# A change to a kernel

A Trainium2 kernel in raw Bass for eight cores. Each change is traced through the code before it is run; then its result is given, and at the end why.

## The inputs

From the reference program:

~~~python
kernel_name = 'mk_adaln_d1_jaxref_2048_075c8a'
~~~

The reference program's inputs, by name, type and shape, before any split over the cores:

~~~text
L0_attn_x: float32 [4, 2048, 2048]
L0_attn_wq: float32 [2048, 2048]
L0_attn_wk: float32 [2048, 2048]
L0_attn_wv: float32 [2048, 2048]
L0_attn_wo: float32 [2048, 2048]
L0_ffn_w1: float32 [8192, 2048]
L0_ffn_w2: float32 [8192, 2048]
L0_ffn_w3: float32 [2048, 8192]
L0_c: float32 [4, 2048]
L0_wmod: float32 [2048, 12288]
~~~

## The kernel

This version passes the check below. Parts that the changes do not touch are left out, as marked.

~~~python
import math
from contextlib import ExitStack
import numpy as np
import concourse.bass as bass
import concourse.mybir as mybir
from concourse.bass_utils import run_bass_kernel_spmd
F32 = mybir.dt.float32
BF16 = mybir.dt.bfloat16
AF = mybir.ActivationFunctionType
ALU = mybir.AluOpType
AX = mybir.AxisListType
B, T, D, NH, HD = 4, 2048, 2048, 16, 128
DFF = 8192
NKC = D // 128
NFC = DFF // 128
OWN = 1024
NTT = OWN // 128
SCALE_S = 1.0 / math.sqrt(HD)
MAGIC = 12582912.0
MODV = (2, 4, 3, 5)
TWO_PI = 2.0 * math.pi
CW1 = float(np.float32(TWO_PI))
CW2 = float(np.float32(np.float64(TWO_PI) - np.float64(np.float32(TWO_PI))))
CW3 = float(np.float64(TWO_PI) - np.float64(np.float32(TWO_PI)) - np.float64(CW2))
R2PI = float(np.float32(1.0 / TWO_PI))
PI_HALF = float(np.float32(math.pi / 2))
PI_HALF_LO = float(np.float64(math.pi / 2) - np.float64(np.float32(math.pi / 2)))
PI_F = float(np.float32(math.pi))
NU = NH * NTT
def unit_items(u):
    h, i = u // 8, u % 8
    if h < 12:
        g = h // 4 + 1
        p = [("K", h + 1, t) for t in range(4)] + [("Q", h + 1, t) for t in range(2)]
        p += [("V", g, 4 * (h % 4) + t) for t in range(4)]
        place = {0: (0, 1), 1: (2, "a"), 2: (3, "m0"), 3: (4, "a"),
                 4: (5, 6), 5: (7, "a"), 6: (8, "m1"), 7: (9, "a")}[i]
    elif h < 15:
        p = [("K", h + 1, t) for t in range(4)] + [("Q", h + 1, t) for t in range(2)]
        place = {0: (0, None), 1: (1, "a"), 2: (2, "m0"), 3: (None, "a"),
                 4: (3, None), 5: (4, "a"), 6: (5, "m1"), 7: (None, "a")}[i]
    else:
        p = []
        place = {0: (None, None), 1: (None, "a"), 2: ("m0", None), 3: (None, "a"),
                 4: (None, None), 5: (None, "a"), 6: ("m1", None), 7: (None, "a")}[i]
    out = []
    for w in place:
        if w is None or (w == "a" and u < 3):
            out.append(None)
        elif w == "a":
            out.append(("AV", (u - 3) // 2, 0))
        elif w == "m0" or w == "m1":
            out.append(("M", 2 * h + (w == "m1"), 0))
        else:
            out.append(p[w])
    return out
ITEMS = []
for tg in range(4):
    ITEMS.append(("K", 0, tg))
    if tg < 2:
        ITEMS.append(("Q", 0, tg))
    ITEMS += [("V", 0, 4 * tg + t) for t in range(4)]
for u in range(NU):
    ITEMS += [it for it in unit_items(u) if it]
ITEMS.append(("AV", 63, 0))
INDEX = {it: n for n, it in enumerate(ITEMS)}
FREED = []
for n, it in enumerate(ITEMS):
    FREED.append(n // 2 + 1)
DONE = {it: n + 1 for it, n in INDEX.items()}
ROPE_ORDER = [n for n, it in enumerate(ITEMS) if it[0] in "KQ"]
ROPED = {ITEMS[n]: m for m, n in enumerate(ROPE_ORDER)}
PIECES = [("k", 0), ("q", 0)]
for h in range(NH):
    if h < 15:
        PIECES += [("k", h + 1), ("q", h + 1)]
    PIECES += [("m", 4 * h + j) for j in range(4)]
PIECE = {pc: n for n, pc in enumerate(PIECES)}
def piece_item(n):
    kind, i = PIECES[n]
    return {"k": ("K", i, 3), "q": ("Q", i, 1), "m": ("M", i // 2, 0)}[kind]
def piece_done(n):
    return DONE[piece_item(n)]
UNIT_OF = {it: u for u in range(NU) for it in unit_items(u) if it}
PIECES_AT = {u: [n for n in range(5, len(PIECES))
                 if UNIT_OF.get(piece_item(n - 5), -1) + 1 == u] for u in range(NU)}
ABS_AT = [range(9 * u // 4, min(256, 9 * (u + 1) // 4)) for u in range(NU)]
ON_DVE = [n % 9 in (1, 4, 7) for n in range(256)]
ABS_CNT = [sum(1 for m in range(n + 1) if ON_DVE[m] == ON_DVE[n]) for n in range(256)]
NABS_D = sum(ON_DVE)
NABS = 256 - NABS_D
def build(nc):
    x_d = nc.dram_tensor("x", [T, D], F32, kind="ExternalInput").ap()
    cvec_d = nc.dram_tensor("cvec", [128, NKC], F32, kind="ExternalInput").ap()
    pos_d = nc.dram_tensor("pos", [1, T], F32, kind="ExternalInput").ap()
    wmc_d = nc.dram_tensor("wmc", [8, 128, NKC, 512], F32, kind="ExternalInput").ap()
    wmr_d = nc.dram_tensor("wmr", [D, 4 * D], F32, kind="ExternalInput").ap()
    wq_d = nc.dram_tensor("wq", [NH, 128, NKC, 128], F32, kind="ExternalInput").ap()
    wk_d = nc.dram_tensor("wk", [NH, 128, NKC, 128], F32, kind="ExternalInput").ap()
    wv_d = nc.dram_tensor("wv", [4, 128, NKC, 512], F32, kind="ExternalInput").ap()
    wo_d = nc.dram_tensor("wo", [4, 128, NKC, 512], F32, kind="ExternalInput").ap()
    w1_d = nc.dram_tensor("w1", [NFC, 128, NKC * 128], F32, kind="ExternalInput").ap()
    w2_d = nc.dram_tensor("w2", [NFC, 128, NKC * 128], F32, kind="ExternalInput").ap()
    w3_d = nc.dram_tensor("w3", [4 * 16, 128, 4 * 512], F32, kind="ExternalInput").ap()
    out_d = nc.dram_tensor("out", [OWN, D], F32, kind="ExternalOutput").ap()
    y_d = nc.dram_tensor("yspill", [NH, 128, OWN], BF16, kind="Internal").ap()
    x2_d = nc.dram_tensor("x2spill", [OWN, D], F32, kind="Internal").ap()
    row_d = nc.dram_tensor("modrow", [4, D], F32, kind="Internal").ap()
# ... lines 109 to 112 left out
    base = (nc.sbuf_base + 31) & ~31
    def sb(name, shape, dtype, kb):
        return nc.alloc_sbuf_tensor_at(name, shape, dtype, offset=base + int(kb * 1024)).ap()
    idf = sb("idf", [128, 128], F32, 0)
# ... lines 117 to 127 left out
    nm = sb("nm", [128, 8], F32, 4.28125)
    lsum = sb("lsum", [128, 8], F32, 4.3125)
# ... lines 130 to 142 left out
    pex = sb("pex", [128, 2 * 2048], BF16, 149)
# ... lines 144 to 191 left out
    PA = nc.alloc_psum_tensor("PA", [128, 2048], F32).ap()
    PB = nc.alloc_psum_tensor("PB", [128, 1024], F32).ap()
    PC = nc.alloc_psum_tensor("PC", [128, 1024], F32).ap()
    stack = ExitStack()
    def sem(name):
        return stack.enter_context(nc.semaphore(name))
    def sems(name, n):
        return [sem("%s%d" % (name, i)) for i in range(n)]
# ... lines 200 to 209 left out
    p_rot, p_kq, v_abs = sem("p_rot"), sem("p_kq"), sem("v_abs")
    v_max, v_bias, v_gate = sem("v_max"), sem("v_bias"), sem("v_gate")
    v_rec, v_norm, v_tc, v_row = sem("v_rec"), sem("v_norm"), sem("v_tc"), sem("v_row")
# ... lines 213 to 219 left out
    a_rope, a_silu, a_std, a_ln, a_exp = (
        sem("a_rope"), sem("a_silu"), sem("a_std"), sem("a_ln"), sem("a_exp"))
# ... lines 222 to 225 left out
    pe_mod, pe_ln, pe_g, pe_s, pe_t = (
        sem("pe_mod"), sem("pe_ln"), sem("pe_g"), sem("pe_s"), sem("pe_t"))
# ... lines 228 to 230 left out
    def part(t, i, n):
        return t[:, i * n:(i + 1) * n]
    G = [part(PC, 0, 512), part(PC, 1, 512)]
    TB = [part(PB, 0, 512).bitcast(BF16), part(PB, 1, 512).bitcast(BF16)]
    LNB = [part(PA, i, 512).bitcast(BF16) for i in range(4)] + TB
# ... lines 236 to 240 left out
    ACC = [part(PA, i, 512) for i in range(4)] + [part(PB, i, 512) for i in range(2)] + G
# ... lines 242 to 245 left out
    LAST_PROJ = DONE[("Q", 15, 1)]
    mxt, amx, ainv, s3, dd, ms, rs3, m3 = [part(tok8, i, 8) for i in range(8)]
    def freed_for(items):
        need = [0, 0]
        for it in items:
            n = INDEX[it]
            need[n % 2] = max(need[n % 2], FREED[n])
        return need
    def chunk(n):
        return flat[n // 128][(n % 128) * 131072:(n % 128 + 1) * 131072].rearrange(
            "(p n) -> p n", p=128)
    def ring_of(tau, hf):
        if tau >= 128:
            return 380 + 2 * (tau - 128) + hf
        return 3 * tau + hf - 4 if tau >= 2 else tau
    def weights(tau, hf):
        return part(wld0, 2 * tau + hf, 1024) if tau < 2 else part(wld, ring_of(tau, hf) % 4, 1024)
    RING = [(tau, 2) for tau in range(2)]
    RING += [(tau, hf) for tau in range(2, 128) for hf in range(3)]
    RING += [(tau, hf) for tau in range(128, 192) for hf in range(2)]
    def sync_program(e):
# ... lines 267 to 281 left out
        def load_abs(n):
            e.dma_start(out=part(absr, n % 4, 1024), in_=chunk(n)).then_inc(abs_ld[n % 4], 16)
# ... lines 284 to 287 left out
        for u in range(NU):
            for n in ABS_AT[u]:
                if n + 4 < 256:
                    e.wait_ge(v_abs if ON_DVE[n] else a_abs, ABS_CNT[n])
                    load_abs(n + 4)
            p = (u - 4) // 2
# ... lines 294 to 304 left out
            if u == 122:
                e.wait_ge(v_norm, 121)
                e.wait_ge(row_st, 64 * 3)
                e.dma_start(out=gab[:, :],
                            in_=row_d[0:1, :].broadcast_to((128, D))).then_inc(ga_ld, 16)
            if u in (118, 120, 124):
# ... lines 311 to 314 left out
                e.dma_start(out=ysb[:, h0 * OWN:h1 * OWN].rearrange("p (h t) -> p h t", h=h1 - h0),
                            in_=y_d[h0:h1, :, :].rearrange("h p t -> p h t")).then_inc(y_ld, 16)
        e.wait_ge(pe_g, DONE[("AV", 63, 0)])
        e.dma_start(out=part(xres, 0, 2048), in_=x_d[0:128, :]).then_inc(xr_ld[0], 16)
        e.wait_ge(a_abs, NABS)
# ... lines 320 to 338 left out
        def slot_free(n):
            m = n - 4
            if m < 0:
                e.wait_ge(v_h2, 2 * NTT)
            elif RING[m][1] == 2:
                e.wait_ge(a_abs, NABS + RING[m][0] + 1)
            else:
                e.wait_ge(v_t, 2 * RING[m][0] + RING[m][1] + 1)
        def load_tile(tau):
            src = (w1_d, w2_d)[tau % 2][tau // 2] if tau < 128 else w3_d[tau - 128]
            for hf in range(2 if tau >= 2 else 0):
                n = ring_of(tau, hf)
                slot_free(n)
                e.dma_start(out=part(wld, n % 4, 1024),
                            in_=part(src, hf, 1024)).then_inc(w_ld[n % 4], 16)
            if tau < 128:
                n = ring_of(tau, 2)
                slot_free(n)
                e.dma_start(out=part(wld, n % 4, 1024),
                            in_=chunk(256 + tau)).then_inc(w_ld[n % 4], 16)
        for tau in range(128):
            load_tile(tau)
        def load_x2(m):
            dgq, tt = m // 8, m % 8
            e.dma_start(out=xo[tt][:, :],
                        in_=x2_d[tt * 128:(tt + 1) * 128, dgq * 512:(dgq + 1) * 512]).then_inc(
                x2_ld[tt], 16)
        def store_out(m):
            dgq, tt = m // 8, m % 8
            e.wait_ge(v_out, m + 1)
            e.dma_start(out=out_d[tt * 128:(tt + 1) * 128, dgq * 512:(dgq + 1) * 512],
                        in_=xo[tt][:, :]).then_inc(out_st[tt], 16)
# ... lines 371 to 392 left out
    def gpsimd_program(e):
        def load_mod(m):
            if m >= 4:
                e.wait_ge(pe_mod, m - 3)
            e.dma_start(out=part(mring, m % 4, NKC * 512),
                        in_=wmc_d[m].rearrange("p k n -> p (k n)")).then_inc(mod_ld[m % 4], 16)
        def load_piece(n):
            kind, i = PIECES[n]
            if n >= 5:
                e.wait_ge(pe_g, piece_done(n - 5))
            if kind == "m":
                v, kc = MODV[i // 16] - 2, i % 16
                src = wmr_d[kc * 128:(kc + 1) * 128, v * D:(v + 1) * D]
            else:
                src = (wk_d if kind == "k" else wq_d)[i].rearrange("p k n -> p (k n)")
            e.dma_start(out=part(wrg, n % 5, 2048), in_=src).then_inc(wr_ld[n % 5], 16)
        def load_wv(g, q):
            if g:
                e.wait_ge(pe_g, DONE[("V", g - 1, 15)])
            e.dma_start(out=part(wvb, q, 2048),
                        in_=wv_d[g][:, 4 * q:4 * q + 4, :].rearrange("p k n -> p (k n)")).then_inc(
                wv_ld[q], 16)
        def load_wo(c, q):
            e.dma_start(out=part(wob[c], q, 2048),
                        in_=wo_d[c][:, 4 * q:4 * q + 4, :].rearrange("p k n -> p (k n)")).then_inc(
                wo_ld[c], 16)
        def rotate(kind, h, t):
# ... lines 420 to 425 left out
            if m:
                e.wait_ge(p_kq, m)
            e.tensor_tensor(out=rt2[0:32, :], in0=src[32:64, :], in1=sinT[32:64, cs],
                            op=ALU.mult).then_inc(p_rot)
# ... lines 430 to 436 left out
            e.tensor_tensor(out=dst[0:64, cs], in0=src[0:64, :], in1=rt2[:, :],
                            op=ALU.add).then_inc(p_kq)
        for m in range(7):
            load_mod(m)
# ... lines 441 to 451 left out
        for u in range(NU):
# ... lines 453 to 458 left out
            if 98 <= u < 114 and u % 2 == 0:
                e.wait_ge(pe_g, DONE[("AV", 47, 0)])
                load_wo((u - 98) // 8, (u - 98) // 2 % 4)
            elif 118 <= u < 126:
# ... lines 463 to 470 left out
        for f in range(NFC):
# ... lines 472 to 474 left out
            e.tensor_tensor(out=sqacc[:, :], in0=sqacc[:, :], in1=ubuf[:, :],
                            op=ALU.add).then_inc(p_sq)
    def vector_program(e):
        e.memset(cst[:, 0:1], 1e-5)
# ... lines 479 to 494 left out
        for q in range(4):
# ... lines 496 to 501 left out
            e.tensor_scalar(out=rn[:, :], in0=ra[:, :], scalar1=R2PI, scalar2=MAGIC,
                            op0=ALU.mult, op1=ALU.add).then_inc(v_rope)
            e.wait_ge(v_rope, n + 2)
            e.tensor_scalar_add(out=rn[:, :], in0=rn[:, :], scalar1=-MAGIC).then_inc(v_rope)
# ... lines 506 to 508 left out
            e.scalar_tensor_tensor(out=rr[:, :], in0=rn[:, :], scalar=-CW1, in1=ra[:, :],
                                   op0=ALU.mult, op1=ALU.add).then_inc(v_rope)
            for i, cw in enumerate((CW2, CW3)):
                e.wait_ge(v_rope, n + 4 + i)
                e.scalar_tensor_tensor(out=rr[:, :], in0=rn[:, :], scalar=-cw, in1=rr[:, :],
                                       op0=ALU.mult, op1=ALU.add).then_inc(v_rope)
            e.wait_ge(v_rope, n + 6)
            if tb == 0:
# ... lines 517 to 519 left out
            else:
                e.tensor_scalar(out=ra[:, :], in0=rr[:, :], scalar1=-PI_F, scalar2=CW1,
                                op0=ALU.is_lt, op1=ALU.mult).then_inc(v_rope)
                e.wait_ge(v_rope, n + 7)
                e.tensor_tensor(out=rr[:, :], in0=rr[:, :], in1=ra[:, :], op=ALU.add).then_inc(v_rope)
            e.wait_ge(v_rope, n + 8)
            e.tensor_scalar(out=ra[:, :], in0=rr[:, :], scalar1=PI_F, scalar2=-CW1,
                            op0=ALU.is_gt, op1=ALU.mult).then_inc(v_rope)
            e.wait_ge(v_rope, n + 9)
            e.tensor_tensor(out=rr[:, :], in0=rr[:, :], in1=ra[:, :], op=ALU.add).then_inc(v_rope)
            e.wait_ge(v_rope, n + 10)
            e.tensor_scalar(out=rr[:, :], in0=rr[:, :], scalar1=-PI_F, scalar2=PI_F,
                            op0=ALU.max, op1=ALU.min).then_inc(v_rope)
        def ln_evict(m):
            tg, kp = m // 8, m % 8
            e.wait_ge(pe_ln, m + 1)
            for kc in (2 * kp, 2 * kp + 1):
                e.tensor_scalar(out=h_sb[:, kc * T + tg * 512:kc * T + (tg + 1) * 512],
                                in0=part(LNB[m % 6], kc % 2, 512), scalar1=modc[:, kc:kc + 1],
                                scalar2=modc[:, 16 + kc:17 + kc], op0=ALU.mult,
                                op1=ALU.add).then_inc(v_ln)
        def ln_stats(t):
            q = t % 4
            if t >= 4 and t % 2 == 0:
                e.wait_ge(v_ag, t - 2)
            e.wait_ge(x_ld[q], 16 * (t // 4 + 1))
            for c in range(4):
                i = e.bn_stats(out=st4[:, q * 24 + c * 6:q * 24 + (c + 1) * 6],
                               in_=xrg[:, q * 2048 + c * 512:q * 2048 + (c + 1) * 512])
            i.then_inc(v_bn)
        def ln_means(p):
            if p >= 2:
                e.wait_ge(v_rs, 2 * p - 2)
                e.wait_ge(a_std, p - 1)
            e.wait_ge(v_bn, 2 * p + 2)
            for q in (2 * p % 4, 2 * p % 4 + 1):
                e.bn_aggr(out=mv4[:, 2 * q:2 * q + 2], in_=part(st4, q, 24)).then_inc(v_ag)
        def ln_scales(p):
            q = 2 * p % 4
            e.wait_ge(a_std, p + 1)
            if p >= 2:
                e.wait_ge(v_xh, 2 * p - 2)
            e.reciprocal(out=ln4[:, 4 + q:6 + q], in_=ln4[:, q:q + 2]).then_inc(v_rs)
            e.wait_ge(v_rs, 2 * p + 1)
            e.scalar_tensor_tensor(out=ln4[:, 8 + q:10 + q],
                                   in0=mv4.rearrange("p (q t) -> p q t", t=2)[:, q:q + 2, 0],
                                   scalar=-1.0, in1=ln4[:, 4 + q:6 + q], op0=ALU.mult,
                                   op1=ALU.mult).then_inc(v_rs)
            e.wait_ge(v_rs, 2 * p + 2)
        def ln_apply(t):
            q = t % 4
            if t >= 6:
                e.wait_ge(pe_ln, 8 * ((t - 6) // 4 + 1))
            e.tensor_scalar(out=xh[t % 6], in0=part(xrg, q, 2048), scalar1=ln4[:, 4 + q:5 + q],
                            scalar2=ln4[:, 8 + q:9 + q], op0=ALU.mult, op1=ALU.add).then_inc(v_xh)
        def ln_pair(p):
            ln_stats(2 * p)
            ln_stats(2 * p + 1)
            ln_means(p)
            ln_scales(p)
            ln_apply(2 * p)
            ln_apply(2 * p + 1)
# ... lines 582 to 584 left out
        e.tensor_reduce(out=modc[:, :], in_=G[0][:, 0:64].rearrange("p (n t) -> p n t", t=2),
                        axis=AX.X, op=ALU.add).then_inc(v_ca)
        e.wait_ge(v_ca, 1)
        e.tensor_scalar_add(out=modc[:, 0:16], in0=modc[:, 0:16], scalar1=1.0).then_inc(v_ca)
# ... lines 589 to 597 left out
        def add_row(i):
# ... lines 599 to 607 left out
            e.tensor_tensor(out=modacc[:, :], in0=G[n % 2], in1=modacc[:, :],
                            op=ALU.add).then_inc(g_free[n % 2])
            if i % 8 == 7:
                e.wait_ge(g_free[n % 2], FREED[n])
                if v == 0 or v == 3:
                    ng = 4 if v else 0
                    e.tensor_scalar(out=modt[:, :], in0=modacc[:, :], scalar1=0.0, scalar2=2.0,
                                    op0=ALU.is_ge, op1=ALU.mult).then_inc(v_gate)
                    e.wait_ge(v_gate, ng + 1)
                    e.tensor_scalar_add(out=modt[:, :], in0=modt[:, :], scalar1=-1.0).then_inc(v_gate)
                    e.wait_ge(v_gate, ng + 2)
                    e.tensor_tensor(out=modacc[:, :], in0=modacc[:, :], in1=modt[:, :],
                                    op=ALU.mult).then_inc(v_gate)
                    e.wait_ge(v_gate, ng + 3)
                    e.tensor_scalar_max(out=modacc[:, :], in0=modacc[:, :],
                                        scalar1=0.25).then_inc(v_gate)
                    e.wait_ge(v_gate, ng + 4)
                    e.tensor_tensor(out=modacc[:, :], in0=modacc[:, :], in1=modt[:, :],
                                    op=ALU.mult).then_inc(v_row)
                else:
                    e.tensor_scalar_add(out=modacc[:, :], in0=modacc[:, :],
                                        scalar1=1.0 if v == 1 else 0.0).then_inc(v_row)
        def unit_evict(it):
            if it and it[0] == "M":
                add_row(it[1])
        def copy_t(u):
            for hf in range(2):
                e.wait_ge(pe_t, 2 * u + hf + 1)
                e.tensor_copy(out=ptr4[:, 8 * hf:8 * hf + 8, u % 4 * 128:(u % 4 + 1) * 128],
                              in_=TB[hf].rearrange("p (k s) -> p k s", k=8)).then_inc(v_tc)
        def abs_sum(n):
            e.wait_ge(abs_ld[n % 4], 16 * (n // 4 + 1))
            e.tensor_reduce(out=accw[:, n:n + 1], in_=part(absr, n % 4, 1024), axis=AX.X,
                            op=ALU.add, apply_absolute_value=True).then_inc(v_abs)
        for u in range(NU):
            e.wait_ge(pe_s, u + 1)
            e.tensor_reduce(out=nm[:, u % 4:u % 4 + 1], in_=PA[:, :], axis=AX.X, op=ALU.max,
                            negate=True).then_inc(v_max)
            e.wait_ge(v_max, u + 1)
            e.tensor_scalar_mul(out=nm[:, 4 + u % 4:5 + u % 4], in0=nm[:, u % 4:u % 4 + 1],
                                scalar1=SCALE_S).then_inc(v_bias)
            if u:
                unit_evict(unit_items(u - 1)[1])
            if u:
                copy_t(u - 1)
            e.wait_ge(a_exp, u + 1)
            e.reciprocal(out=lsum[:, 4 + u % 4:5 + u % 4],
                         in_=lsum[:, u % 4:u % 4 + 1]).then_inc(v_rec)
            e.wait_ge(v_rec, u + 1)
            e.tensor_scalar_mul(out=part(pex, u % 2, 2048), in0=part(pex, u % 2, 2048),
                                scalar1=lsum[:, 4 + u % 4:5 + u % 4]).then_inc(v_norm)
            unit_evict(unit_items(u)[0])
            for n in ABS_AT[u]:
                if ON_DVE[n]:
                    abs_sum(n)
        copy_t(NU - 1)
        e.wait_ge(a_abs, NABS)
        e.wait_ge(v_abs, NABS_D)
        e.tensor_reduce(out=wss[:, 0:2], in_=accw[:, 0:256].rearrange("p (w n) -> p w n", w=2),
                        axis=AX.X, op=ALU.add).then_inc(v_ws)
        def residual(tt, c):
            xt = part(xres, tt % 2, 2048)
            if c == 0:
                e.wait_ge(xr_ld[tt % 2], 16 * (tt // 2 + 1))
            e.wait_ge(pe_wo, 4 * tt + 2 * c + 2)
            if tt or c:
                e.wait_ge(v_x2, 2 * tt + c)
            e.tensor_tensor(out=atmp[:, :], in0=part(PA, c, 1024), in1=part(gab, c, 1024),
                            op=ALU.mult).then_inc(v_ev)
            e.wait_ge(v_ev, 2 * tt + c + 1)
            e.tensor_tensor(out=part(xt, c, 1024), in0=part(xt, c, 1024), in1=atmp[:, :],
                            op=ALU.add).then_inc(v_x2)
        def modulate(tt):
            h2 = h2b[tt % 2][:, :]
            if tt == 0:
                e.wait_ge(cs_ld, 32)
            if tt >= 2:
                e.wait_ge(a_qs, tt - 1)
            e.wait_ge(a_mean, tt + 1)
            e.scalar_tensor_tensor(out=h2, in0=part(xres, tt % 2, 2048), scalar=mv[:, 0:1],
                                   in1=cbb[:, :], op0=ALU.add, op1=ALU.mult).then_inc(v_h2)
            e.wait_ge(a_std2, tt + 1)
            e.reciprocal(out=mv[:, 3:4], in_=mv[:, 2:3]).then_inc(v_rs2)
            e.wait_ge(v_rs2, tt + 1)
            e.wait_ge(v_h2, 2 * tt + 1)
            e.scalar_tensor_tensor(out=h2, in0=h2, scalar=mv[:, 3:4], in1=sbb[:, :],
                                   op0=ALU.mult, op1=ALU.add).then_inc(v_h2)
            e.wait_ge(v_h2, 2 * tt + 2)
            if tt:
                e.wait_ge(v_tk, 6 * tt)
            e.tensor_reduce(out=tk[:, 1:2], in_=h2, axis=AX.X, op=ALU.max,
                            apply_absolute_value=True).then_inc(v_mx2)
        def token_scale(tt):
            n = 6 * tt
            if tt == 0:
                e.wait_ge(pe_ws, 1)
                e.tensor_scalar(out=wsm[:, 0:2], in0=G[0][:, 0:2], scalar1=1.0 / (DFF * D),
                                scalar2=1e-5, op0=ALU.mult, op1=ALU.max).then_inc(v_ws)
                e.wait_ge(v_ws, 2)
                e.reciprocal(out=rws[:, 0:2], in_=wsm[:, 0:2]).then_inc(v_ws)
            e.wait_ge(a_rt, tt + 1)
            e.reciprocal(out=tk[:, 3:4], in_=tk[:, 2:3]).then_inc(v_tk)
            e.wait_ge(v_mx2, tt + 1)
            e.wait_ge(v_tk, n + 1)
            e.tensor_scalar(out=tk[:, 4:5], in0=tk[:, 1:2], scalar1=tk[:, 3:4], scalar2=1e-5,
                            op0=ALU.mult, op1=ALU.max).then_inc(v_tk)
            e.wait_ge(v_tk, n + 2)
            e.reciprocal(out=tk[:, 5:6], in_=tk[:, 4:5]).then_inc(v_tk)
            if tt:
                e.wait_ge(a_qm, tt)
# ... lines 718 to 729 left out
        def put_du(tt):
            e.wait_ge(pe_du, tt + 1)
            e.tensor_copy(out=part(du1, tt, 128), in_=G[1][:, 0:128]).then_inc(v_du)
# ... lines 733 to 743 left out
        def make_tern(tau):
            if 3 <= tau < 131:
                e.wait_ge(pe_f, 2 * (tau - 3) + (2 if tau > 3 else 3))
            elif tau >= 131 and tau % 16 == 2:
                e.wait_ge(pe_acc, 8 * ((tau - 131) // 16 + 1))
# ... lines 749 to 751 left out
            for hf in range(2):
                e.wait_ge(a_mg, 2 * tau + hf + 1)
                e.tensor_scalar(out=part(tn, hf, 1024), in0=weights(tau, hf),
                                scalar1=MAGIC, scalar2=-1.0, op0=ALU.subtract,
                                op1=ALU.max).then_inc(v_t)
            e.wait_ge(v_t, 2 * tau + 2)
            e.tensor_scalar_min(out=tn, in0=tn, scalar1=1.0).then_inc(v_tern)
        def gate_mult(f):
# ... lines 760 to 764 left out
            if f:
                e.wait_ge(v_mx, 2 * f)
                e.tensor_tensor(out=mxb[:, :], in0=mxb[:, :], in1=part(hff, f, OWN),
                                op=ALU.max).then_inc(v_mx)
            else:
                e.tensor_copy(out=mxb[:, :], in_=part(hff, 0, OWN)).then_inc(v_mx)
            e.wait_ge(v_mx, 2 * f + 1)
            e.scalar_tensor_tensor(out=mxb[:, :], in0=part(hff, f, OWN), scalar=-1.0,
                                   in1=mxb[:, :], op0=ALU.mult, op1=ALU.max).then_inc(v_mx)
        e.wait_ge(a_qs, NTT - 1)
        make_tern(0)
# ... lines 776 to 778 left out
        for f in range(NFC):
            if f:
                gate_mult(f - 1)
            if f == NFC - 1:
                e.wait_ge(a_abs, NABS + 128)
                e.tensor_reduce(out=wss[:, 2:3], in_=accw[:, 256:384], axis=AX.X,
                                op=ALU.add).then_inc(v_ws)
                e.wait_ge(pe_ws, 2)
                e.tensor_scalar(out=wsm[:, 2:3], in0=PA[:, 0:1], scalar1=1.0 / (DFF * D),
                                scalar2=1e-5, op0=ALU.mult, op1=ALU.max).then_inc(v_ws)
                e.wait_ge(v_ws, 5)
                e.reciprocal(out=rws[:, 2:3], in_=wsm[:, 2:3]).then_inc(v_ws)
            if f < NFC - 1:
                make_tern(2 * f + 2)
            e.wait_ge(pe_f, 4 * f + 2 if f else 3)
            if f:
                e.wait_ge(p_sq, f)
# ... lines 796 to 800 left out
        e.tensor_reduce(out=mxt, in_=PA[:, 0:512].bitcast(BF16).rearrange("p (t n) -> p t n", t=8),
                        axis=AX.X, op=ALU.max, apply_absolute_value=True).then_inc(v_bd)
        e.wait_ge(v_bd, 1)
        e.tensor_tensor(out=mxt, in0=mxt, in1=d2c[:, :], op=ALU.mult).then_inc(v_bd)
        e.wait_ge(v_bd, 2)
        e.tensor_scalar_max(out=amx, in0=mxt, scalar1=1e-8).then_inc(v_bd)
        e.wait_ge(v_bd, 3)
        e.reciprocal(out=ainv, in_=amx).then_inc(v_bd)
        e.wait_ge(v_bd, 4)
        e.scalar_tensor_tensor(out=s3, in0=ainv, scalar=127.0, in1=d2c[:, :], op0=ALU.mult,
# ... lines 811 to 816 left out
        e.wait_ge(pe_bd, 2)
        e.tensor_copy(out=sbc[:, :], in_=PA[:, 1024:2048]).then_inc(v_bd)
        e.wait_ge(v_bd, 7)
        def quant3(k3):
            if k3 == 3:
                e.wait_ge(pe_bd, 3)
            elif k3 % 2 and k3 >= 4:
                e.wait_ge(a_q3, k3 // 2 - 1)
            e.tensor_tensor(out=qt3[k3 % 4][:, :], in0=part(hff, k3, OWN), in1=sbc[:, :],
                            op=ALU.mult).then_inc(v_qt)
            if k3 % 2 == 0:
                e.wait_ge(v_qt, k3 + 1)
                e.tensor_scalar(out=part(hff, k3, OWN), in0=qt3[k3 % 4][:, :], scalar1=MAGIC,
                                scalar2=MAGIC, op0=ALU.add, op1=ALU.subtract).then_inc(v_q3)
        def out_scale():
            e.tensor_tensor(out=dd, in0=d2c[:, :], in1=d2c[:, :], op=ALU.mult).then_inc(v_bd)
            e.wait_ge(pe_bd, 3)
            e.wait_ge(v_bd, 8)
            e.scalar_tensor_tensor(out=ms, in0=PB[:, 0:8], scalar=1.0 / DFF, in1=dd, op0=ALU.mult,
                                   op1=ALU.mult).then_inc(v_bd)
        def out_scale2():
            e.wait_ge(a_bd, 1)
            e.reciprocal(out=rs3, in_=ms).then_inc(v_bd)
            e.wait_ge(v_bd, 10)
            e.tensor_tensor(out=m3, in0=mxt, in1=rs3, op=ALU.mult).then_inc(v_bd)
            e.wait_ge(v_bd, 11)
            e.tensor_scalar(out=m3, in0=m3, scalar1=1e-5, scalar2=1.0 / 127.0, op0=ALU.max,
                            op1=ALU.mult).then_inc(v_bd)
            e.wait_ge(v_bd, 12)
            e.tensor_scalar_mul(out=m3, in0=m3, scalar1=wsm[:, 2:3]).then_inc(v_bd)
            e.wait_ge(v_bd, 13)
            e.wait_ge(gb_ld, 16)
        def finish(m):
            dgq, tt = m // 8, m % 8
            if m == 0:
                e.wait_ge(a_q3, NFC // 2)
            e.wait_ge(pe_acc, m + 1)
            e.scalar_tensor_tensor(out=part(etmp, m % 2, 512), in0=ACC[tt], scalar=m3[:, tt:tt + 1],
                                   in1=part(gbb, dgq, 512), op0=ALU.mult,
                                   op1=ALU.mult).then_inc(v_acc)
            e.wait_ge(x2_ld[tt], 16 * (dgq + 1))
            e.wait_ge(v_acc, m + 1)
            e.tensor_tensor(out=xo[tt][:, :], in0=xo[tt][:, :], in1=part(etmp, m % 2, 512),
                            op=ALU.add).then_inc(v_out)
        for j in range(64):
            if j < 16:
# ... lines 863 to 873 left out
    def scalar_program(e):
        e.wait_ge(v_const, 1)
        e.activation(out=tab[:, 4:5], in_=tab[:, 3:4], func=AF.Ln).then_inc(a_rope)
        e.wait_ge(ld_small, 80)
        e.wait_ge(a_rope, 1)
        for j in range(2):
            e.activation(out=tab[:, 5 + 2 * j:6 + 2 * j], in_=tab[:, j:j + 1], func=AF.Identity,
                         scale=tab[:, 4:5]).then_inc(a_rope)
        e.wait_ge(a_rope, 3)
        e.activation(out=tab[:, 6:7], in_=tab[:, 5:6], func=AF.Exp, scale=-1.0 / 64.0).then_inc(a_rope)
        e.activation(out=tab[:, 7:8], in_=tab[:, 7:8], func=AF.Exp, scale=-1.0 / 64.0).then_inc(a_rope)
        e.wait_ge(a_rope, 5)
        e.activation(out=tab[:, 7:8], in_=tab[:, 7:8], func=AF.Identity,
                     scale=tab[:, 2:3]).then_inc(a_rope)
        e.activation(out=cvec[:, NKC:2 * NKC], in_=cvec[:, 0:NKC], func=AF.Silu).then_inc(a_silu)
        for q in range(4):
            e.wait_ge(v_rope, 11 * q + 11)
            e.activation(out=(cosT, sinT)[q % 2][:, (q // 2) * 1024:(q // 2 + 1) * 1024],
                         in_=rr[:, :], func=AF.Sin).then_inc(a_rope)
        def ln_std(p):
            q = 2 * p % 4
            e.wait_ge(v_ag, 2 * p + 2)
            if p >= 2:
                e.wait_ge(v_rs, 2 * p - 2)
            e.activation(out=ln4[:, q:q + 2],
                         in_=mv4.rearrange("p (q t) -> p q t", t=2)[:, q:q + 2, 1],
                         func=AF.Sqrt, bias=cst[:, 0:1]).then_inc(a_std)
        def ln_evict(m):
            tg, kp = m // 8, m % 8
            e.wait_ge(pe_ln, m + 1)
            for kc in (2 * kp, 2 * kp + 1):
                e.activation(out=h_sb[:, kc * T + tg * 512:kc * T + (tg + 1) * 512],
                             in_=part(LNB[m % 6], kc % 2, 512), func=AF.Identity,
                             scale=modc[:, kc:kc + 1], bias=modc[:, 16 + kc:17 + kc]).then_inc(a_ln)
        def evict(it):
            if it is None or it[0] == "M":
                return
            n = INDEX[it]
            ps = G[n % 2]
            e.wait_ge(pe_g, n + 1)
            if it[0] in "KQ":
                m = ROPED[it]
                if m >= 2:
                    e.wait_ge(p_kq, m - 1)
                e.activation(out=raw[m % 2][:, :], in_=ps[:, :],
                             func=AF.Identity).then_inc(g_free[n % 2])
            elif it[0] == "V":
                _, g, t = it
                e.activation(out=part(part(vsb, g % 2, NKC * 512), t, 512), in_=ps[:, :],
                             func=AF.Identity).then_inc(g_free[n % 2])
            else:
                p = it[1]
                if p < 60:
                    if p >= 2:
                        e.wait_ge(y_st[p % 2], 16 * (p // 2))
                    dst = part(yst, p % 2, 256)
                else:
                    dst = part(part(ysb, 15, OWN), p - 60, 256)
                e.activation(out=dst, in_=ps[:, 0:256], func=AF.Identity).then_inc(g_free[n % 2])
        for p in range(3):
            ln_std(p)
        e.wait_ge(v_ca, 2)
        for kp in range(0, 8, 2):
            ln_evict(kp)
        for tg in range(4):
            evict(("K", 0, tg))
            if tg < 2:
                evict(("Q", 0, tg))
                ln_std(2 * tg + 3)
            for t in range(4):
                evict(("V", 0, 4 * tg + t))
                if tg < 3 and t == 0:
                    ln_std(min(2 * tg + 4, 7))
                if tg < 3 and t:
                    for kp in ((0,), (2,), (4, 6))[t - 1]:
                        ln_evict(8 * tg + 8 + kp)
        def abs_sum(n, buf, ld, cnt):
            e.wait_ge(ld, cnt)
            e.activation(out=buf, in_=buf, func=AF.Abs, accum_out=accw[:, n:n + 1]).then_inc(a_abs)
        for u in range(NU):
            if u:
                evict(unit_items(u - 1)[1])
            e.wait_ge(v_bias, u + 1)
            if u >= 2:
                e.wait_ge(pe_t, 2 * u - 2)
            e.activation(out=part(pex, u % 2, 2048), in_=PA[:, :], func=AF.Exp,
                         bias=nm[:, 4 + u % 4:5 + u % 4], scale=SCALE_S,
                         accum_out=lsum[:, u % 4:u % 4 + 1]).then_inc(a_exp)
            evict(unit_items(u)[0])
            for n in ABS_AT[u]:
                if not ON_DVE[n]:
                    abs_sum(n, part(absr, n % 4, 1024), abs_ld[n % 4], 16 * (n // 4 + 1))
        evict(unit_items(NU - 1)[1])
        evict(("AV", 63, 0))
        def stats2(tt):
            xt = part(xres, tt % 2, 2048)
            e.wait_ge(v_x2, 2 * tt + 2)
            if tt >= 2:
                e.wait_ge(pe_qt, 2 * tt - 2)
            if tt:
                e.wait_ge(a_std2, tt)
            e.activation(out=qtb[tt % 2][:, :], in_=xt, func=AF.Identity,
                         accum_out=tk[:, 8:9]).then_inc(a_st2)
            if tt:
                e.wait_ge(v_h2, 2 * tt)
            e.wait_ge(a_st2, 2 * tt + 1)
            e.activation(out=mv[:, 0:1], in_=tk[:, 8:9], func=AF.Identity,
                         scale=-1.0 / D).then_inc(a_mean)
            e.wait_ge(a_mean, tt + 1)
            e.activation(out=qtb[tt % 2][:, :], in_=xt, func=AF.Square, bias=mv[:, 0:1],
                         accum_out=mv[:, 1:2]).then_inc(a_st2)
            e.wait_ge(a_st2, 2 * tt + 2)
            e.activation(out=mv[:, 2:3], in_=mv[:, 1:2], func=AF.Sqrt, scale=1.0 / D,
                         bias=cst[:, 0:1]).then_inc(a_std2)
        def square2(tt):
            e.wait_ge(v_h2, 2 * tt + 2)
            if tt >= 2:
                e.wait_ge(pe_qt, 2 * tt - 2)
            e.activation(out=qtb[tt % 2][:, :], in_=h2b[tt % 2][:, :], func=AF.Square,
                         accum_out=tk[:, 7:8]).then_inc(a_sq2)
            e.wait_ge(a_sq2, tt + 1)
            e.activation(out=tk[:, 2:3], in_=tk[:, 7:8], func=AF.Sqrt, scale=1.0 / D,
                         bias=cst[:, 1:2]).then_inc(a_rt)
        def quantise(tt):
            e.wait_ge(v_tk, 6 * tt + 4)
            e.activation(out=h2b[tt % 2][:, :], in_=h2b[tt % 2][:, :], func=AF.Identity,
                         scale=tk[:, 6:7], bias=cst[:, 2:3]).then_inc(a_qm)
            e.wait_ge(a_qm, tt + 1)
            e.activation(out=qtb[tt % 2][:, :], in_=h2b[tt % 2][:, :], func=AF.Identity,
                         bias=cst[:, 3:4]).then_inc(a_qs)
        def copy_q(tt):
            for hf in range(2):
                e.wait_ge(pe_qt, 2 * tt + hf + 1)
                e.activation(out=q123[:, 8 * hf:8 * hf + 8, tt * 128:(tt + 1) * 128],
                             in_=TB[hf].rearrange("p (k s) -> p k s", k=8),
                             func=AF.Identity).then_inc(a_q12)
        def round_w(tau):
            col = tau % 2 if tau < 128 else 2
# ... lines 1012 to 1017 left out
            for hf in range(2):
# ... lines 1019 to 1021 left out
                e.activation(out=weights(tau, hf), in_=weights(tau, hf), func=AF.Identity,
                             scale=rws[:, col:col + 1], bias=cst[:, 2:3]).then_inc(a_mg)
            if 2 <= tau < 128:
                sum_w3(tau)
        def sum_w3(tau):
            n = ring_of(tau, 2)
            abs_sum(256 + tau, part(wld, n % 4, 1024), w_ld[n % 4], 16 * (n // 4 + 1))
        def square_h(f):
            e.wait_ge(v_h, f + 1)
            e.activation(out=ubuf[:, :], in_=part(hff, f, OWN), func=AF.Square).then_inc(a_sqh)
        for tt in range(NTT + 1):
            if tt == NTT - 1:
# ... lines 1034 to 1046 left out
        for f in range(NFC):
# ... lines 1048 to 1051 left out
            e.wait_ge(v_u1, f + 1)
            e.activation(out=ubuf[:, :], in_=ubuf[:, :], func=AF.Silu).then_inc(a_su)
            round_w(2 * f + 3 if f < NFC - 1 else 128)
        square_h(NFC - 1)
        round_w(129)
        for j in range(62):
            round_w(130 + j)
            if j < 16:
                for k3 in (4 * j + 1, 4 * j + 3):
                    e.wait_ge(v_qt, k3 + 1)
                    e.activation(out=qt3[k3 % 4][:, :], in_=qt3[k3 % 4][:, :], func=AF.Identity,
                                 bias=cst[:, 2:3]).then_inc(a_m3)
                    e.wait_ge(a_m3, k3 // 2 + 1)
                    e.activation(out=part(hff, k3, OWN), in_=qt3[k3 % 4][:, :], func=AF.Identity,
                                 bias=cst[:, 3:4]).then_inc(a_q3)
            if j == 1:
                e.wait_ge(v_bd, 9)
                e.activation(out=ms, in_=ms, func=AF.Sqrt, bias=cst[:, 1:2]).then_inc(a_bd)
    def tensor_program(e):
        e.wait_ge(v_hl, 4)
# ... lines 1072 to 1081 left out
        def ln_transpose(tg, kps):
            e.wait_ge(v_xh, 4 * tg + 4)
            for kp in kps:
                m = 8 * tg + kp
                if m == 0:
                    e.wait_ge(v_ca, 2)
                if m >= 6:
                    e.wait_ge((a_ln, v_ln)[m % 2], 2 * ((m - 6) // 2 + 1))
                for kc in (2 * kp, 2 * kp + 1):
                    for tq in range(4):
                        i = e.matmul(part(LNB[m % 6], 4 * (kc % 2) + tq, 128),
                                     part(xh[(4 * tg + tq) % 6], kc, 128), idb[:, :],
                                     is_transpose=True)
                i.then_inc(pe_ln)
        def bank_wait(n):
            if n >= 2:
                e.wait_ge(g_free[n % 2], FREED[n - 2])
        def project(kind, h, t):
# ... lines 1100 to 1115 left out
            i.then_inc(pe_g)
        def weigh_values(p):
            n, h = INDEX[("AV", p, 0)], p // 4
            vs = part(vsb, (h // 4) % 2, NKC * 512)
            bank_wait(n)
            if p % 16 == 0:
                for b, cnt in enumerate(freed_for([("V", h // 4, t) for t in range(16)])):
                    e.wait_ge(g_free[b], cnt)
            e.wait_ge(v_tc, 4 * p + 4)
            for kk in range(NKC):
                i = e.matmul(G[n % 2][:, 0:256],
                             vs[:, kk * 512 + (h % 4) * 128:kk * 512 + (h % 4 + 1) * 128],
                             ptr[:, kk * 512 + (p % 2) * 256:kk * 512 + (p % 2 + 1) * 256],
                             start=(kk == 0), stop=(kk == NKC - 1))
            i.then_inc(pe_g)
        def mod_rows(i):
            n = INDEX[("M", i, 0)]
            bank_wait(n)
            for r in range(2):
                pc = PIECE[("m", 2 * i + r)]
                kc = (2 * i + r) % 16
                e.wait_ge(wr_ld[pc % 5], 16 * (pc // 5 + 1))
                for j in range(4):
                    ins = e.matmul(G[n % 2][32 * j:32 * j + 32, :], part(smat, kc, 32),
                                   part(part(wrg, pc % 5, 2048), j, 512),
                                   start=(r == 0), stop=(r == 1))
            ins.then_inc(pe_g)
        def item(it):
            if it is None:
                return
            if it[0] == "AV":
                weigh_values(it[1])
            elif it[0] == "M":
                mod_rows(it[1])
            else:
                project(*it)
        def scores(u):
            h, i = u // 8, u % 8
            if i == 0:
                e.wait_ge(p_kq, 6 * (h + 1))
            if u:
                e.wait_ge(a_exp, u)
            for kb in range(4):
                ins = e.matmul(part(PA, kb, 512), part(part(qsb, h % 2, OWN), i, 128),
                               part(part(ksb, h % 2, T), kb, 512), start=True, stop=True)
            ins.then_inc(pe_s)
        def transpose_p(u):
            e.wait_ge(v_norm, u + 1)
            for hf in range(2):
                if u:
                    e.wait_ge(v_tc, 2 * u - 1 + hf)
                for j in range(8):
                    i = e.matmul(part(TB[hf], j, 128), part(part(pex, u % 2, 2048), 8 * hf + j, 128),
                                 idb[:, :], is_transpose=True)
                i.then_inc(pe_t)
        ln_transpose(0, range(8))
        for tg in range(4):
            e.wait_ge(a_ln, 8 * tg + 8)
            e.wait_ge(v_ln, 8 * tg + 8)
            project("K", 0, tg)
            if tg < 2:
                project("Q", 0, tg)
            for t in range(4):
                project("V", 0, 4 * tg + t)
                if tg < 3 and t:
                    ln_transpose(tg + 1, ((0, 1), (2, 3), (4, 5, 6, 7))[t - 1])
        for u in range(NU):
            scores(u)
            if u:
                transpose_p(u - 1)
            item(unit_items(u)[0])
            item(unit_items(u)[1])
        transpose_p(NU - 1)
        weigh_values(63)
        def transpose_q(tt):
            e.wait_ge(a_qs, tt + 1)
            for hf in range(2):
                if tt:
                    e.wait_ge(a_q12, 2 * tt - 1 + hf)
                for j in range(8):
                    i = e.matmul(part(TB[hf], j, 128), part(qtb[tt % 2], 8 * hf + j, 128),
                                 idb[:, :], is_transpose=True)
                i.then_inc(pe_qt)
            e.wait_ge(v_dg, tt + 1)
            if tt:
                e.wait_ge(v_du, tt)
            e.matmul(G[1][:, 0:128], onf[:, :], dg1[tt % 2][:, :], start=True, stop=True).then_inc(pe_du)
        e.wait_ge(y_ld, 48)
        for b, cnt in enumerate(freed_for([("AV", p, 0) for p in range(60, 64)])):
            e.wait_ge(g_free[b], cnt)
        e.wait_ge(a_exp, NU)
        for tt in range(NTT):
            for c in range(4):
                if tt == 0:
                    e.wait_ge(wo_ld[c], 64)
                else:
                    e.wait_ge(v_ev, 2 * tt - 1 + c // 2)
                for kc in range(NKC):
                    i = e.matmul(part(PA, c, 512),
                                 ysb[:, kc * OWN + tt * 128:kc * OWN + (tt + 1) * 128],
                                 part(wob[c], kc, 512), start=(kc == 0), stop=(kc == NKC - 1))
                i.then_inc(pe_wo)
                if tt == 0 and c == 1:
                    e.wait_ge(v_ws, 1)
                    e.matmul(G[0][:, 0:2], onf[:, :], wss[:, 0:2], start=True,
                             stop=True).then_inc(pe_ws)
                if tt >= 2 and c == 3:
                    transpose_q(tt - 2)
        transpose_q(NTT - 2)
        def product(f, w, us, th):
            tn = part(tern, (2 * f + w) % 3, 2048)
            for kc in range(NKC):
                i = e.matmul(part(us[f % 2], th, 512), part(tn, kc, 128),
                             q12[:, kc * OWN + th * 512:kc * OWN + (th + 1) * 512],
                             start=(kc == 0), stop=(kc == NKC - 1))
            i.then_inc(pe_f)
        e.wait_ge(a_q12, 8)
        e.wait_ge(v_ev, 16)
        for w, us in enumerate((U1, U2)):
            e.wait_ge(v_tern, w + 1)
            product(0, w, us, 0)
# ... lines 1237 to 1239 left out
        for f in range(NFC):
            for w, us in enumerate((U1, U2)):
# ... lines 1242 to 1246 left out
                if f == NFC - 1 and w == 0:
                    e.wait_ge(v_h, NFC - 1)
                    e.wait_ge(v_ws, 4)
                    e.matmul(PA[:, 0:1], onf[:, :], wss[:, 2:3], start=True,
                             stop=True).then_inc(pe_ws)
        e.wait_ge(v_mx, 2 * NFC)
        e.wait_ge(v_ws, 5)
# ... lines 1254 to 1298 left out
def _host_prep(inputs, b, half):
    x = np.asarray(inputs["L0_attn_x"][b])
    own = half * OWN
    pos = (np.arange(T) + own) % T
    c = np.asarray(inputs["L0_c"][b])
    return {"x": np.ascontiguousarray(x[pos]).astype(np.float32),
            "cvec": np.ascontiguousarray(c.reshape(NKC, 128).T).astype(np.float32),
            "pos": pos.astype(np.float32).reshape(1, T)}
def _til(w, no, ni):
    return np.ascontiguousarray(
        np.asarray(w).reshape(no // 128, 128, ni // 128, 128).transpose(0, 3, 2, 1)
    ).astype(np.float32)
def _wide(w):
    return np.ascontiguousarray(
        np.asarray(w).T.reshape(NKC, 128, 4, 512).transpose(2, 1, 0, 3)).astype(np.float32)
# ... lines 1314 to 1336 left out
    for core in range(8):
# ... lines 1338 to 1343 left out
    for core in range(8):
# ... lines 1345 to 1349 left out
~~~

## The check

Each version is built for the chip and then run in the instruction-level simulator with its race detector on. The run must end, and the outputs must be finite and agree with the reference within bounds. A version can fail by a data race, a semaphore race, a deadlock, NaN or inf, wrong values, a read of memory that it has not written, or a refusal by the build. The simulator fills memory that was never written with NaN and refuses most reads of bytes that still belong to an earlier tile.

## Change 1, to the kernel above

~~~diff
--- before.py
+++ after.py
@@ -33,22 +33,22 @@
         g = h // 4 + 1
         p = [("K", h + 1, t) for t in range(4)] + [("Q", h + 1, t) for t in range(2)]
         p += [("V", g, 4 * (h % 4) + t) for t in range(4)]
-        place = {0: (0, 1), 1: (2, "a"), 2: (3, "m0"), 3: (4, "a"),
-                 4: (5, 6), 5: (7, "a"), 6: (8, "m1"), 7: (9, "a")}[i]
+        place = {0: (0, "a"), 1: (1, 2), 2: (3, "a"), 3: (4, "m0"),
+                 4: (5, "a"), 5: (6, 7), 6: (8, "a"), 7: (9, "m1")}[i]
     elif h < 15:
         p = [("K", h + 1, t) for t in range(4)] + [("Q", h + 1, t) for t in range(2)]
-        place = {0: (0, None), 1: (1, "a"), 2: (2, "m0"), 3: (None, "a"),
-                 4: (3, None), 5: (4, "a"), 6: (5, "m1"), 7: (None, "a")}[i]
+        place = {0: (0, "a"), 1: (1, None), 2: (2, "a"), 3: (3, "m0"),
+                 4: (4, "a"), 5: (5, None), 6: ("m1", "a"), 7: (None, None)}[i]
     else:
         p = []
-        place = {0: (None, None), 1: (None, "a"), 2: ("m0", None), 3: (None, "a"),
-                 4: (None, None), 5: (None, "a"), 6: ("m1", None), 7: (None, "a")}[i]
+        place = {0: (None, "a"), 1: ("m0", None), 2: (None, "a"), 3: (None, None),
+                 4: (None, "a"), 5: ("m1", None), 6: (None, "a"), 7: (None, None)}[i]
     out = []
     for w in place:
-        if w is None or (w == "a" and u < 3):
+        if w is None or (w == "a" and u < 4):
             out.append(None)
         elif w == "a":
-            out.append(("AV", (u - 3) // 2, 0))
+            out.append(("AV", (u - 4) // 2, 0))
         elif w == "m0" or w == "m1":
             out.append(("M", 2 * h + (w == "m1"), 0))
         else:
@@ -62,7 +62,7 @@
     ITEMS += [("V", 0, 4 * tg + t) for t in range(4)]
 for u in range(NU):
     ITEMS += [it for it in unit_items(u) if it]
-ITEMS.append(("AV", 63, 0))
+ITEMS += [("AV", 62, 0), ("AV", 63, 0)]
 INDEX = {it: n for n, it in enumerate(ITEMS)}
 FREED = []
 for n, it in enumerate(ITEMS):
@@ -639,27 +639,41 @@
             e.wait_ge(abs_ld[n % 4], 16 * (n // 4 + 1))
             e.tensor_reduce(out=accw[:, n:n + 1], in_=part(absr, n % 4, 1024), axis=AX.X,
                             op=ALU.add, apply_absolute_value=True).then_inc(v_abs)
+        def row_max(u):
+            for hf in range(2):
+                e.wait_ge(pe_s, 2 * u + hf + 1)
+                c = 2 * (u % 2) + hf
+                e.tensor_reduce(out=nm[:, c:c + 1], in_=part(PA, hf, 1024), axis=AX.X, op=ALU.max,
+                                negate=True).then_inc(v_max)
+            e.wait_ge(v_max, 2 * u + 2)
+            c = 2 * (u % 2)
+            e.tensor_scalar(out=nm[:, 4 + u % 4:5 + u % 4], in0=nm[:, c:c + 1],
+                            scalar1=nm[:, c + 1:c + 2], scalar2=SCALE_S, op0=ALU.min,
+                            op1=ALU.mult).then_inc(v_bias)
+        def normalise(u):
+            c = 2 * (u % 2)
+            e.wait_ge(a_exp, 2 * u + 2)
+            e.tensor_tensor(out=lsum[:, 4 + u % 2:5 + u % 2], in0=lsum[:, c:c + 1],
+                            in1=lsum[:, c + 1:c + 2], op=ALU.add).then_inc(v_rec)
+            e.wait_ge(v_rec, 2 * u + 1)
+            e.reciprocal(out=lsum[:, 6 + u % 2:7 + u % 2],
+                         in_=lsum[:, 4 + u % 2:5 + u % 2]).then_inc(v_rec)
+            e.wait_ge(v_rec, 2 * u + 2)
+            e.tensor_scalar_mul(out=part(pex, u % 2, 2048), in0=part(pex, u % 2, 2048),
+                                scalar1=lsum[:, 6 + u % 2:7 + u % 2]).then_inc(v_norm)
         for u in range(NU):
-            e.wait_ge(pe_s, u + 1)
-            e.tensor_reduce(out=nm[:, u % 4:u % 4 + 1], in_=PA[:, :], axis=AX.X, op=ALU.max,
-                            negate=True).then_inc(v_max)
-            e.wait_ge(v_max, u + 1)
-            e.tensor_scalar_mul(out=nm[:, 4 + u % 4:5 + u % 4], in0=nm[:, u % 4:u % 4 + 1],
-                                scalar1=SCALE_S).then_inc(v_bias)
+            row_max(u)
+            if u >= 2:
+                copy_t(u - 2)
             if u:
-                unit_evict(unit_items(u - 1)[1])
-            if u:
-                copy_t(u - 1)
-            e.wait_ge(a_exp, u + 1)
-            e.reciprocal(out=lsum[:, 4 + u % 4:5 + u % 4],
-                         in_=lsum[:, u % 4:u % 4 + 1]).then_inc(v_rec)
-            e.wait_ge(v_rec, u + 1)
-            e.tensor_scalar_mul(out=part(pex, u % 2, 2048), in0=part(pex, u % 2, 2048),
-                                scalar1=lsum[:, 4 + u % 4:5 + u % 4]).then_inc(v_norm)
-            unit_evict(unit_items(u)[0])
+                normalise(u - 1)
+            for it in unit_items(u):
+                unit_evict(it)
             for n in ABS_AT[u]:
                 if ON_DVE[n]:
                     abs_sum(n)
+        copy_t(NU - 2)
+        normalise(NU - 1)
         copy_t(NU - 1)
         e.wait_ge(a_abs, NABS)
         e.wait_ge(v_abs, NABS_D)
@@ -956,14 +970,17 @@
             e.wait_ge(v_bias, u + 1)
             if u >= 2:
                 e.wait_ge(pe_t, 2 * u - 2)
-            e.activation(out=part(pex, u % 2, 2048), in_=PA[:, :], func=AF.Exp,
-                         bias=nm[:, 4 + u % 4:5 + u % 4], scale=SCALE_S,
-                         accum_out=lsum[:, u % 4:u % 4 + 1]).then_inc(a_exp)
+            for hf in range(2):
+                c = 2 * (u % 2) + hf
+                e.activation(out=part(pex, 2 * (u % 2) + hf, 1024), in_=part(PA, hf, 1024),
+                             func=AF.Exp, bias=nm[:, 4 + u % 4:5 + u % 4], scale=SCALE_S,
+                             accum_out=lsum[:, c:c + 1]).then_inc(a_exp)
             evict(unit_items(u)[0])
             for n in ABS_AT[u]:
                 if not ON_DVE[n]:
                     abs_sum(n, part(absr, n % 4, 1024), abs_ld[n % 4], 16 * (n // 4 + 1))
         evict(unit_items(NU - 1)[1])
+        evict(("AV", 62, 0))
         evict(("AV", 63, 0))
         def stats2(tt):
             xt = part(xres, tt % 2, 2048)
@@ -1152,13 +1169,16 @@
         def scores(u):
             h, i = u // 8, u % 8
             if i == 0:
-                e.wait_ge(p_kq, 6 * (h + 1))
-            if u:
-                e.wait_ge(a_exp, u)
+                e.wait_ge(p_kq, 6 * h + 5)
+            elif i == 4:
+                e.wait_ge(p_kq, 6 * h + 6)
             for kb in range(4):
+                if u and kb % 2 == 0:
+                    e.wait_ge(a_exp, 2 * u - 1 + kb // 2)
                 ins = e.matmul(part(PA, kb, 512), part(part(qsb, h % 2, OWN), i, 128),
                                part(part(ksb, h % 2, T), kb, 512), start=True, stop=True)
-            ins.then_inc(pe_s)
+                if kb % 2:
+                    ins.then_inc(pe_s)
         def transpose_p(u):
             e.wait_ge(v_norm, u + 1)
             for hf in range(2):
@@ -1181,10 +1201,11 @@
                     ln_transpose(tg + 1, ((0, 1), (2, 3), (4, 5, 6, 7))[t - 1])
         for u in range(NU):
             scores(u)
+            item(unit_items(u)[0])
+            item(unit_items(u)[1])
             if u:
                 transpose_p(u - 1)
-            item(unit_items(u)[0])
-            item(unit_items(u)[1])
+        weigh_values(62)
         transpose_p(NU - 1)
         weigh_values(63)
         def transpose_q(tt):
@@ -1203,7 +1224,7 @@
         e.wait_ge(y_ld, 48)
         for b, cnt in enumerate(freed_for([("AV", p, 0) for p in range(60, 64)])):
             e.wait_ge(g_free[b], cnt)
-        e.wait_ge(a_exp, NU)
+        e.wait_ge(a_exp, 2 * NU)
         for tt in range(NTT):
             for c in range(4):
                 if tt == 0:
~~~

### Trace

**Step 1. The diff in order.**
- `unit_items`: `place` moves each "a" to even `i`. AV p moves from unit 2p+3 to 2p+4. This shifts `ITEMS`, `INDEX` and `DONE`.
- `ITEMS` tail: AV 62 and AV 63 follow the units.
- DVE `row_max`: two half reductions of `PA`. `pe_s` and `v_max` count 2 per unit, and `nm` columns are 2*(u%2)+hf.
- DVE `normalise`: adds two sums, then reciprocal and multiply. `v_rec` counts 2 per unit, and it runs one unit late. `copy_t` runs two units late.
- ACT: exp in two halves, `a_exp` 2 per unit, and `evict(("AV", 62, 0))` added.
- PE `scores`: `p_kq` wait becomes 6h+5 at i=0 and 6h+6 at i=4, with `a_exp` waits per half.
- PE loop: items come before `transpose_p(u - 1)`, and `weigh_values(62)` comes before the last transpose.
- PE tail: `a_exp` wait becomes 2*NU.

**Step 2. AV placement.** Are all AVs present once? Every head has "a" at i=0,2,4,6. u=0 and 2 give None, u=4 gives p=0, u=126 gives p=61, and the tail adds 62 and 63. That makes 64. Each item n still frees bank n%2 once, so `FREED[n] = n//2+1` holds.

**Step 3. Does AV p have its transposes?** AV 0 at u=4 waits `v_tc` ≥ 4, the copies of units 0 and 1. `copy_t(1)` runs in DVE trip 3 and needs `transpose_p(1)`, issued in PE trip 2. Middle: AV 30 at u=64 needs `copy_t(61)`, DVE trip 63. Last: AV 62 needs 252 and `copy_t(125)` is in trip 127. After it, `transpose_p(127)` waits `v_norm` 128, from `normalise(127)`, which follows `copy_t(126)`. The transposes for that copy were issued in PE trip 127. No cycle.

**Step 4. Is `ptr4` overwritten early?** `copy_t(4)` writes slot 0, read by AV 0 in PE trip 4. `transpose_p(4)` comes in PE trip 5, and the copy waits `pe_t` ≥ 9. The Trainium skill's TensorE page states that matmuls complete in program order, so AV 0 has finished. `copy_t(126)` writes slot 2 while AV 62 reads slots 0 and 1. Closed by `e.wait_ge(pe_t, 2 * u + hf + 1)`.

**Step 5. PA halves.** `scores(1)` waits `a_exp` ≥ 1 before banks 0 and 1, and ≥ 2 before banks 2 and 3. Exp(0) waits `v_bias` ≥ 1, which follows `v_max` ≥ 2, so both reductions have also finished. `pe_s` rises after kb=1 and kb=3, giving 2u+1 and 2u+2. At u=127 the counts are 255 and 256. No bank is shared between engines at once.

**Step 6. `nm`, `lsum`, `pex`.** The min of two negated maxima is the negated overall maximum, then times `SCALE_S`. The sums occupy columns 0 to 3, totals 4 and 5, reciprocals 6 and 7, inside the 8 columns. Exp(u) rewrites `pex` and sum slot u%2 after `pe_t` ≥ 2u-2, which covers `transpose_p(u-2)`, itself behind `v_norm` of u-2. Each same-engine read follows a `v_rec` or `v_max` wait. Operands are [128,1] SBUF fp32 scalars. Legal.

**Step 7. `vsb` reuse.** V(2,0) is projected at u=37 and overwrites group 0, last read by AV 15 at u=34. V(3,0) is at u=69, AV 31 at u=66. PE order plus `pe_g` closes it.

**Step 8. `scores` at i=0, `p_kq`.** Which rotation is number 6h+6? For head h+1 the list `p` gives K0,K1,K2,K3,Q0,Q1, and the placement keeps that order. Thus 6h+5 covers all of K and Q0, and Q1 is first read at i=4. For h ≥ 1 the new wait is right.

**Step 9. The same question for head 0.** Its order comes from the prologue: `ITEMS.append(("K", 0, tg))`, then `if tg < 2: ITEMS.append(("Q", 0, tg))`. The roped order is K0 (m=0), Q0 (1), K1 (2), Q1 (3), K2 (4), K3 (5). Count 5 therefore covers K2, and the sixth increment is K3. Q1 is not the last one here.

**Step 10. Does `scores(0)` read K3?** With h=0, i=0, the loop `for kb in range(4)` reads `part(part(ksb, h % 2, T), kb, 512)`. kb=3 reads `ksb` columns 1536 to 2047, the K tile t=3. The gate is now `e.wait_ge(p_kq, 5)`, where it was 6. The `p_kq` 6 wait comes only at u=4.

**Step 11. Does something else order K3's rotation before that matmul?** For u=0 the `a_exp` waits are skipped. On PE, V items after `project("K", 0, 3)` wait `g_free`, which ACT raises when K3 is copied into `raw`. That orders ACT's copy, not the GPSIMD `tensor_tensor(... out=dst[0:64, cs] ...).then_inc(p_kq)` that follows it. ACT's wait for K3 is `p_kq` ≥ m-1 = 4, short of its own rotation. `raw` reuse by K(1,0) (m=6) waits `p_kq` ≥ 5, also short, and lies after `scores(0)`. Parts of `rotate`, its prologue calls and `project` are left out; the shown `e.wait_ge(p_kq, m)` and ACT's buffering match increments in roped order, and the old 6(h+1) matches one per tile. No printed line closes this.

**Step 12. Correction on timing.** V12 to V15 take time on PE, so K3's rotation may be finished by then. That would save the values but provide no ordering edge. The GPSIMD write of `ksb` columns 1536 to 2047 and the PE read remain unordered. If the rotation were late, the bytes would not yet hold K3.

**Step 13. Remaining places.** Pieces: K(h+1)'s piece waits Q(h,1), in unit 8(h-1)+4 or +5, ahead of unit 8h. m(4h+3) waits K3 at 8h+2 and is used by i=7 or 6. `load_wo` at u=98 waits AV 47, now in unit 98, whose bank needs only K(13,1) evicted, with no later Pool work. ABS loads: sync trip u has already issued those for u+1, so a store wait met in ACT trip u+1 does not block. The hidden sync and Pool waits cannot be judged. The final `a_exp` 256 matches 2*128.

**Step 14. Weighing.** Buffers, counts and cycles close except one. The relaxed `p_kq` wait assumes Q1 is rotated last, which is false for head 0, where K3 is last and all four K tiles are read at once. The forecast is a race on `ksb` between GPSIMD's K3 rotation and the fourth matmul of `scores(0)`. The missing order exists on every schedule, while a read of unwritten bytes is only possible.

Verdict before the run: it fails with a data race (chance of passing: 6 in 100).

### Result

The version failed with a data race.

~~~text
RaceCondition: Single-core race (core 0)
READ(ksb_65) without proper synchronization with prior op WRITE(ksb_65) which is Pool instruction #50, but this READ is only synchronized with Pool instructions through #46.
Prior Instruction I-2105 :  PL TensorCopy out=[dt.bfloat16@ksb_65_set+263680:[[4096, 64], [1, 512]]] in=[dt.float32@raw1_76_set+32768:[[512, 64], [1, 512]]] 
Current Instruction I-13101 :  PE Matmult out=[dt.float32@PA_set+1536:[[2048, 128], [1, 512]]] in=[dt.bfloat16@ksb_65_set+1536:[[4096, 128], [1, 512]], dt.bfloat16@qsb_66_set:[[2048, 128], [1, 128]]] start_tensor_calc=True stop_tensor_calc=True tile_size=(128, 128) tile_position=(0, 0)  update:S[pe_s]++1
~~~

## Trying a fix

Steps 9 to 11 found this. The written `ksb_65` offset 263680 is 64*4096 + 1536, K3's upper partitions; its source `raw1_76` matches m=5. The PE read at offset 1536, `qsb_66` offset 0, is kb=3 of `scores(0)`, gated at 5. Head 0 alone needs 6.

~~~diff
--- before.py
+++ after.py
@@ -1170,5 +1170,5 @@
             h, i = u // 8, u % 8
             if i == 0:
-                e.wait_ge(p_kq, 6 * h + 5)
+                e.wait_ge(p_kq, 6 * h + 5 if h else 6)
             elif i == 4:
                 e.wait_ge(p_kq, 6 * h + 6)
~~~

Count 6 is raised by K3's rotation, so all four reads of `scores(0)` follow it, as before the change. The prologue supplies all six rotations, so the wait adds no cycle. Later heads rotate Q1 last and keep the early start with count 6h+5. The remaining risk is a second fault behind the first, in the sync or Pool lines left out, whose waits may rest on the old AV placement; the printed counts close. Chance of passing: 85 in 100.

The patched version passed the check.

The pass confirms that gate 6 for head 0 closes the race and that no second fault lay behind it for the check; the patched version was not run on a chip. It cures the fault. Only head 0 loses the early start at count 5; later heads keep 6h+5. Head 0's wait at u=4 is now redundant. That the prologue makes all six rotations was a guess at left-out Pool calls, though likely.

## Why change 1 failed

The deciding rule, stated by the Trainium skill's overview, is that engines are ordered only through semaphores; the message reports that no semaphore orders this read after the write. Before the change, `6 * (h + 1)` gave 6 for head 0 and waited for every tile, so the order in which the tiles were rotated did not matter. A chip has the same hazard. The V12 to V15 projections may hide it in time, but nothing guarantees that (not run).

The trace in hindsight. The forecast was right, and by the real cause. Steps 9 and 10 decided it, and step 11 closed the side paths. It rested partly on the left-out `rotate` and gpsimd calls, and the message settles that doubt for this pair.

Step 13 is partly false. "m(4h+3) waits K3 at 8h+2 and is used by i=7 or 6" holds for h < 12. For h = 12 to 14, K3 stands at 8h+3. For h = 15 there is no K item, and M(31) is at i=5, while its piece waits on an M item. The patched version has the same placement, and its pass shows no fault there.

To carry over. When a semaphore count is relaxed to "all but the last tile", list the order in which the increments are made for the prologue as well as for the steady loop, and check which tile is last in each.
